# A change to a kernel

A Trainium2 kernel in Tile. Each change is traced through the code before it is run; then its result is given, and at the end why.

## The inputs

From the reference program:

~~~python
kernel_name = 'mk_sandwich_d1_jaxref_r8_2bfc5d'
~~~

The reference program's inputs, by name, type and shape:

~~~text
L0_attn_x: float32 [8, 512, 128]
L0_attn_wq: float32 [1, 128, 128]
L0_attn_wk: float32 [1, 128, 128]
L0_attn_wv: float32 [1, 128, 128]
L0_attn_wo: float32 [1, 128, 128]
L0_ffn_g1: float32 [128]
L0_ffn_g2: float32 [128]
L0_ffn_w_down: float32 [128, 64]
L0_ffn_wq: float32 [64, 64]
L0_ffn_wk: float32 [64, 64]
L0_ffn_wv: float32 [64, 64]
L0_ffn_w_up: float32 [64, 128]
L0_ffn_router_w: float32 [128, 8]
L0_ffn_w1: float32 [8, 128, 256]
L0_ffn_w2: float32 [8, 256, 128]
L0_ffn_w3: float32 [8, 128, 256]
~~~

## The kernel

This version passes the check below. Parts that the changes do not touch are left out, as marked.

~~~python
from contextlib import ExitStack
import concourse.bass as bass
import concourse.tile as tile
from concourse import mybir
from concourse.masks import make_identity
from concourse._compat import with_exitstack
F32 = mybir.dt.float32
BF16 = mybir.dt.bfloat16
I32 = mybir.dt.int32
AF = mybir.ActivationFunctionType
ALU = mybir.AluOpType
# ... lines 12 to 18 stand in the diff
    ctx: ExitStack,
    tc: tile.TileContext,
    x: bass.AP,
    a_wq: bass.AP,
    a_wk: bass.AP,
    a_wv: bass.AP,
    a_wo: bass.AP,
    g1: bass.AP,
    g2: bass.AP,
    w_down: bass.AP,
    f_wq: bass.AP,
    f_wk: bass.AP,
    f_wv: bass.AP,
    w_up: bass.AP,
    router_w: bass.AP,
    w1: bass.AP,
    w2: bass.AP,
    w3: bass.AP,
    rope_a: bass.AP,
    rope_f: bass.AP,
    out: bass.AP,
):
    nc = tc.nc
    B, T, D = x.shape
    NT = T // P
# ... lines 44 to 50 stand in the diff
    GT = GB * NT
    const = ctx.enter_context(tc.tile_pool(name="const", bufs=1))
    keep = ctx.enter_context(tc.tile_pool(name="keep", bufs=1))
# ... lines 54 to 59 stand in the diff
            psum[name] = stack.enter_context(
                tc.tile_pool(name=f"ps_{name}_{n}", bufs=n, space=bass.MemoryType.PSUM)
            )
    def wide(name):
        return psum["wide"].tile([P, 2, 512], F32, tag="wide", name=name)
    def bank(name):
        return psum["bank"].tile([P, 512], F32, tag="bank", name=name)
    x_all = keep.tile([P, B * NT, D], F32, name="x_all")
    for b in range(B):
        nc.sync.dma_start(
            out=x_all[:, b * NT : (b + 1) * NT, :],
            in_=x[b].rearrange("(t p) d -> p t d", p=P),
        )
    wqk = const.tile([P, 2, 2, D], F32, name="wqk")
    for i, w in enumerate((a_wq, a_wk)):
        nc.scalar.dma_start(out=wqk[:, i, 0, :], in_=w[0])
        nc.scalar.dma_start(out=wqk[:, i, 1, 0 : D // 2], in_=w[0][:, D // 2 : D])
        nc.scalar.dma_start(out=wqk[:, i, 1, D // 2 : D], in_=w[0][:, 0 : D // 2])
    ropea = const.tile([P, 2, T], F32, name="ropea")
    nc.scalar.dma_start(out=ropea, in_=rope_a)
    wv = const.tile([P, D], F32, name="wv")
    nc.scalar.dma_start(out=wv, in_=a_wv[0])
    wo = const.tile([P, D], F32, name="wo")
    nc.scalar.dma_start(out=wo, in_=a_wo[0])
    wdown = const.tile([P, L], F32, name="wdown")
    nc.gpsimd.dma_start(out=wdown, in_=w_down)
    wqkv = const.tile([L, 3, L], F32, name="wqkv")
    for i, w in enumerate((f_wq, f_wk, f_wv)):
        nc.gpsimd.dma_start(out=wqkv[:, i, :], in_=w)
    wup = const.tile([L, D], F32, name="wup")
    nc.gpsimd.dma_start(out=wup, in_=w_up)
    wr = const.tile([P, E], F32, name="wr")
    nc.gpsimd.dma_start(out=wr, in_=router_w)
    g1c = const.tile([P, 1], F32, name="g1c")
    nc.gpsimd.dma_start(out=g1c, in_=g1.rearrange("(p o) -> p o", o=1))
    g2c = const.tile([P, 1], F32, name="g2c")
    nc.gpsimd.dma_start(out=g2c, in_=g2.rearrange("(p o) -> p o", o=1))
    ropef = const.tile([P, NT, 2, HD], F32, name="ropef")
    nc.gpsimd.dma_start(out=ropef, in_=rope_f.rearrange("(t p) s d -> p t s d", p=P))
    w1s = const.tile([P, E, F], F32, name="w1s")
    w3s = const.tile([P, E, F], F32, name="w3s")
    w2s = const.tile([P, E, FC, D], F32, name="w2s")
    for s in range(2):
        es = slice(s * E // 2, (s + 1) * E // 2)
        nc.sync.dma_start(out=w1s[:, es, :], in_=w1[es].rearrange("e d f -> d e f"))
        nc.sync.dma_start(out=w3s[:, es, :], in_=w3[es].rearrange("e d f -> d e f"))
        nc.sync.dma_start(
            out=w2s[:, es, :, :], in_=w2[es].rearrange("e (c f) d -> f e c d", f=P)
        )
    ident = const.tile([P, P], F32, name="ident")
# ... lines 110 to 148 stand in the diff
    half = const.tile([P, 2 * GT], F32, name="half")
    nc.gpsimd.memset(half, -0.5)
    def root(x, tag):
        n = x.shape[1]
        y = stat.tile([P, n], F32, tag=f"root_{tag}", name=f"root_{tag}")
        nc.gpsimd.tensor_tensor(y, x, half[:, :n], ALU.pow)
        return y
    def moments(src, n0, tag, n=NT):
        st = stat.tile([P, n, 6], F32, tag="bnst", name=f"bnst_{tag}_{n0}")
        mv = stat.tile([P, n, 2], F32, tag=f"mv_{tag}", name=f"mv_{tag}_{n0}")
        for i in range(n):
            nc.vector.bn_stats(st[:, i, :], src[:, n0 + i, :])
# ... lines 161 to 163 left out
    def ln_stats(src, n0, tag, n=NT):
        mv = moments(src, n0, tag, n)
        ve = stat.tile([P, n], F32, tag="ve", name=f"ve_{tag}_{n0}")
        nc.vector.tensor_scalar(ve, mv[:, :, 1], EPS, None, ALU.add)
        return mv, root(ve, tag)
    def ln_apply(dst, src, st, i):
        mv, rstd = st
        nc.vector.tensor_scalar(
            dst, src, mv[:, i, 0:1], rstd[:, i : i + 1], ALU.subtract, ALU.mult
        )
    def rms_stats(src, n0, tag, n=NT):
        ss = stat.tile([P, n], F32, tag="ss", name=f"ss_{tag}_{n0}")
        for i in range(n):
            sq = work.tile([P, D], F32, tag="sq", name=f"sq_{tag}_{n0}_{i}", bufs=1)
            nc.scalar.activation(
                sq, src[:, n0 + i, :], AF.Square, accum_out=ss[:, i : i + 1]
            )
        ve = stat.tile([P, n], F32, tag="ve", name=f"vr_{tag}_{n0}")
        nc.vector.tensor_scalar(ve, ss, 1.0 / D, EPS, ALU.mult, ALU.add)
        return root(ve, tag)
    def transposed(src, name, rows=P):
        ps = bank(name)
# ... lines 186 to 191 stand in the diff
        nc.gpsimd.tensor_scalar(d, d, -1.0, None, ALU.mult)
        return d
    x_stats, h_scale = {}, {}
    def stats_x(batches):
        st = ln_stats(x_all, batches[0] * NT, "x", len(batches) * NT)
        for i, b in enumerate(batches):
            x_stats[b] = st[0][:, i * NT : (i + 1) * NT, :], st[1][:, i * NT : (i + 1) * NT]
    class Wide:
        def __init__(self, b):
            self.b = b
            self.tiles = slice(b * NT, (b + 1) * NT)
            self.probs, self.roped = [], []
        def norm(self):
            b = self.b
            mv, rstd = x_stats.pop(b)
            shift = minus_product(mv[:, :, 0], rstd, "shift_x", f"shift_x_{b}")
            self.xn = work.tile([P, NT, D], F32, tag="xn", name=f"xn_{b}")
            for t in range(NT):
                nc.scalar.activation(
                    self.xn[:, t, :],
# ... lines 212 to 216 left out
        def turn(self):
            ps = transposed(self.xn, f"xnT_ps_{self.b}")
            self.xnT = work.tile([P, T], F32, tag="xnT", name=f"xnT_{self.b}")
            nc.scalar.copy(self.xnT, ps)
        def project(self, i):
            b = self.b
            pq = wide(f"pq_{b}_{i}")
            for s in range(2):
                nc.tensor.matmul(pq[:, s, :], wqk[:, i, s, :], self.xnT, start=True, stop=True)
            two = deep.tile([P, 2, T], F32, tag="pk", name=f"two_{b}_{i}", bufs=5)
            nc.vector.tensor_tensor(two, pq, ropea, ALU.mult)
            r = work.tile([P, T], F32, tag=f"roped{i}", name=f"roped_{b}_{i}", bufs=1)
            nc.gpsimd.tensor_tensor(r, two[:, 0, :], two[:, 1, :], ALU.add)
            self.roped.append(r)
        def values(self):
            pv = bank(f"pv_{self.b}")
            for t in range(NT):
# ... lines 234 to 240 stand in the diff
            self.v = work.tile([P, NT, D], F32, tag="v", name=f"v_{self.b}")
            nc.scalar.copy(self.v, pv.rearrange("p (t d) -> p t d", d=D))
        def scores(self, half):
            b = self.b
            q, k = self.roped
            if half == 0:
                self.sums = work.tile([P, NT], F32, tag="sums", name=f"sums_{b}")
            sc = wide(f"sc_{b}_{half}")
            for i in range(2):
# ... lines 250 to 256 stand in the diff
                nmax = deep.tile([P, 1], F32, tag="nmax", name=f"nmax_{b}_{t}")
                nc.vector.tensor_reduce(nmax, sc[:, i, :n], AX.X, ALU.max, negate=True)
                p = deep.tile([P, T], F32, tag="p", name=f"p_{b}_{t}")
                nc.scalar.activation(
                    p[:, :n],
                    sc[:, i, :n],
                    AF.Exp,
                    bias=nmax,
                    accum_out=self.sums[:, t : t + 1],
                )
# ... lines 267 to 312 stand in the diff
        def norm_result(self):
            self.r = ln_stats(h_all, self.b * NT, "r")
            self.shift = minus_product(
                self.r[0][:, :, 0], self.r[1], "shift_r", f"shift_r_{self.b}"
            )
        def add_result(self):
            n0 = self.b * NT
            for t in range(NT):
                nc.scalar.activation(
                    h_all[:, n0 + t, :],
                    h_all[:, n0 + t, :],
# ... lines 324 to 327 left out
        def add(self):
            nc.gpsimd.tensor_tensor(
                x_all[:, self.tiles, :], x_all[:, self.tiles, :], h_all[:, self.tiles, :], ALU.add
            )
        def norm_sum(self):
# ... lines 333 to 335 left out
            nc.vector.tensor_scalar(ve[:, :NT], mv[:, :, 1], EPS, None, ALU.add)
            nc.vector.tensor_scalar(ve[:, NT:], mv[:, :, 1], 1.0 + EPS, EPS**2, ALU.mult, ALU.add)
            kept = keep.tile([P, 2, 2 * NT], F32, name=f"h_scale_{b}")
            nc.gpsimd.tensor_tensor(kept[:, 0, :], ve, half[:, : 2 * NT], ALU.pow)
            for i in range(2):
                at = slice(i * NT, (i + 1) * NT)
                nc.gpsimd.tensor_tensor(kept[:, 1, at], mv[:, :, 0], kept[:, 0, at], ALU.mult)
            nc.gpsimd.tensor_scalar(kept[:, 1, :], kept[:, 1, :], -1.0, None, ALU.mult)
            h_scale[b] = kept
    def split(thirds, x, shape, tag, name, bufs):
        a, b, c = thirds
        nc.gpsimd.tensor_copy(a, x)
        r = work.tile(shape, F32, tag=tag, name=name, bufs=bufs)
        nc.gpsimd.tensor_tensor(r, x, a, ALU.subtract)
        yield
        nc.gpsimd.tensor_copy(b, r)
        nc.gpsimd.tensor_tensor(c, r, b, ALU.subtract)
    made = {}
    def scaled(dst, b, t, i):
        nc.gpsimd.tensor_scalar(
            dst,
            x_all[:, b * NT + t, :],
            h_scale[b][:, 0, i + t : i + t + 1],
            h_scale[b][:, 1, i + t : i + t + 1],
# ... lines 360 to 513 stand in the diff
            for j, pair in parts:
                n = T - j * P
                for i in range(2):
# ... lines 517 to 528 stand in the diff
                [P, 2, T], F32, tag="pk", name=f"pk_{self.name}_{parts[0][0]}_{parts[0][1]}", bufs=5
            )
            c = 0
# ... lines 532 to 551 stand in the diff
                    vpads[self.g][:, j, h, :],
                    self.p[j, h // 2][:, h % 2, :],
                    start=(self.g == 0 and j == 0),
# ... lines 555 to 564 stand in the diff
        pn8 = pn.rearrange("p (n d) -> p n d", d=2 * HD)
        rinv = work.tile([P, NT * H], F32, tag="frinv", name=f"frinv_{b}")
        nc.vector.reciprocal(rinv, pn8[:, :, HD])
        o_nat = work.tile([P, NT, L], F32, tag="o_nat", name=f"o_nat_{b}", bufs=1)
        nc.vector.tensor_tensor(
            o_nat.rearrange("p t (h d) -> p (t h) d", d=HD),
            pn8[:, :, 0:HD],
            rinv.unsqueeze(2).to_broadcast([P, NT * H, HD]),
            ALU.mult,
        )
# ... lines 575 to 583 stand in the diff
        for t in range(NT):
            nc.tensor.matmul(
                pu[:, t * P : (t + 1) * P], onT[:, t * P : (t + 1) * P], wup, start=True, stop=True
            )
        n = slice(b * NT, (b + 1) * NT)
        nc.vector.tensor_tensor(
            h_all[:, n, :], h_all[:, n, :], pu.rearrange("p (t d) -> p t d", d=D), ALU.add
        )
    def route(gr):
        n0 = gr * GT
        rs = rms_stats(h_all, n0, "t", GT)
        yield
        logits = work.tile([P, GT, E], F32, tag="logits", name=f"logits_{gr}")
        for bb in range(GB):
            b = gr * GB + bb
            ts = work.tile([P, NT, D], F32, tag="xn", name=f"ts_{b}")
            for t in range(NT):
                i = bb * NT + t
                nc.vector.tensor_scalar(
                    ts[:, t, :], h_all[:, n0 + i, :], rs[:, i : i + 1], None, ALU.mult
                )
            yield
            ps = transposed(ts, f"tT_ps_{b}")
            nc.scalar.activation(tT_all[:, b, :], ps, AF.Copy, scale=g2c)
            yield
            pl = bank(f"pl_{b}")
            for t in range(NT):
                nc.tensor.matmul(
                    pl[:, t * E : (t + 1) * E],
                    tT_all[:, b, t * P : (t + 1) * P],
                    wr,
                    start=True,
                    stop=True,
                )
            nc.vector.tensor_copy(
                logits[:, bb * NT : (bb + 1) * NT, :],
                pl[:, : NT * E].rearrange("p (t e) -> p t e", e=E),
# ... lines 621 to 627 stand in the diff
            return a.unsqueeze(2).to_broadcast([P, GT, E])
        orders = order.unsqueeze(1).to_broadcast([P, GT, E])
        tt, red = nc.vector.tensor_tensor, nc.vector.tensor_reduce
        top = one("top")
        red(top, logits, AX.X, ALU.max)
        tt(logits, logits, spread(top), ALU.subtract)
        probs = tmp("probs")
        nc.scalar.activation(probs, logits, AF.Exp)
        yield
        total = one("total")
        red(total, probs, AX.X, ALU.add)
        rtotal = one("rtotal")
        nc.vector.reciprocal(rtotal, total)
        tt(probs, probs, spread(rtotal), ALU.mult)
        def first_of_largest(src, n):
            m = one(f"m{n}")
            red(m, src, AX.X, ALU.max)
            eq = tmp("eq")
            tt(eq, src, spread(m), ALU.is_equal)
            tt(eq, eq, orders, ALU.mult)
# ... lines 648 to 652 left out
        yield
        m1, oh1 = first_of_largest(probs, 1)
        yield
        rest = tmp("rest")
        nc.vector.scalar_tensor_tensor(rest, oh1, -2.0, probs, ALU.mult, ALU.add)
        m2, oh2 = first_of_largest(rest, 2)
        yield
        tt(oh1, oh1, oh2, ALU.add)
        tt(oh1, oh1, probs, ALU.mult)
        tt(m1, m1, m2, ALU.add)
        rm = one("rm")
        nc.vector.reciprocal(rm, m1)
        tt(gate_all[:, n0 : n0 + GT, :], oh1, spread(rm), ALU.mult)
    def experts(b):
        def hidden(e):
            hid = deep.tile([P, FC, T], F32, tag="pk", name=f"hid_{b}_{e}", bufs=5)
            for c in range(FC):
                ph = wide(f"ph_{b}_{e}_{c}")
# ... lines 671 to 678 left out
                sil = deep.tile([P, T], F32, tag="p", name=f"sil_{b}_{e}_{c}")
                nc.scalar.activation(sil, ph[:, 0, :], AF.Silu)
                nc.vector.tensor_tensor(hid[:, c, :], sil, ph[:, 1, :], ALU.mult)
            return hid
        def collect(e, hid):
            py = bank(f"py_{b}_{e}")
# ... lines 685 to 693 left out
            for t in range(NT):
                n = b * NT + t
                nc.vector.scalar_tensor_tensor(
# ... lines 697 to 700 left out
                    ALU.mult,
                    ALU.add,
                )
        pending = None
        for e in range(E):
            hid = hidden(e)
            if pending is not None:
# ... lines 708 to 710 left out
    def finish(b):
        st = ln_stats(h_all, b * NT, "o", NT)
        y = work.tile([P, NT, D], F32, tag="xn", name=f"y_{b}")
        for t in range(NT):
            ln_apply(y[:, t, :], h_all[:, b * NT + t, :], st, t)
        nc.gpsimd.tensor_tensor(y, y, x_all[:, b * NT : (b + 1) * NT, :], ALU.add)
        nc.sync.dma_start(out=out[b].rearrange("(t p) d -> p t d", p=P), in_=y)
    side, later = [], []
    def step(tasks):
        while tasks:
            try:
                next(tasks[0])
                return True
            except StopIteration:
                tasks.pop(0)
    def aside():
        step(side) or step(later)
    N = B * NG
    units = [Unit(n) for n in range(N)]
# ... lines 730 to 812 stand in the diff
            w = batches[b - 2] if 0 <= b - 2 < B else None
            if nxt:
                nxt.norm()
            if w:
                w.norm_result()
            if u:
                u.project(0)
            if w:
                w.add_result()
            if v:
                v.turn_probs(0)
                v.turn_probs(1)
            if w:
# ... lines 826 to 831 stand in the diff
            if u:
# ... lines 833 to 873 stand in the diff
    for _ in route(1):
        pass
    for b in range(1, B):
        experts(b)
        finish(b - 1)
    finish(B - 1)
_INS = [
    "L0_attn_x",
    "L0_attn_wq",
    "L0_attn_wk",
    "L0_attn_wv",
# ... lines 885 to 898 left out
def _tables(length, width, head):
    import numpy as np
    f = np.float32
    pos = np.arange(length, dtype=f)
    half = width // 2
    freq = np.power(f(10000.0), -np.arange(half, dtype=f) / f(half)).astype(f)
    rad = (freq[:, None] * pos[None, :]).astype(f)
    cos, sin = np.cos(rad), np.sin(rad)
    mult = f(width ** (-0.5))
    rope_a = np.stack([np.concatenate([cos, cos]), np.concatenate([-sin, sin])], axis=1) * mult
    inv = (f(1.0) / np.power(f(10000.0), np.arange(0, head, 2, dtype=f) / f(head))).astype(f)
# ... lines 910 to 913 left out
    return np.ascontiguousarray(rope_a, dtype=f), np.ascontiguousarray(rope_f, dtype=f)
def kernel(**inputs):
# ... lines 916 to 918 left out
    from concourse import mybir as _mybir
    from concourse.bass_utils import run_bass_kernel_spmd as _run
    nc = _bacc.Bacc("TRN2", target_bir_lowering=False, num_devices=1)
    arrays, args = {}, []
    _, length, width = inputs["L0_attn_x"].shape
    rope_a, rope_f = _tables(length, width, inputs["L0_ffn_wq"].shape[0] // 16)
    given = [(name, inputs[name]) for name in _INS] + [("rope_a", rope_a), ("rope_f", rope_f)]
    for name, value in given:
        a = _np.ascontiguousarray(value)
        arrays[f"in_{name}_dram"] = a
        args.append(nc.dram_tensor(f"in_{name}_dram", a.shape, _mybir.dt.from_np(a.dtype), kind="ExternalInput").ap())
    for i, (shape, dtype) in enumerate(_OUTS):
        dt = _mybir.dt.from_np(_np.dtype(dtype))
        args.append(nc.dram_tensor(f"out_{i}_dram", shape, dt, kind="ExternalOutput").ap())
# ... lines 933 to 937 left out
~~~

## The check

Each version is built for the chip and then run in the instruction-level simulator with its race detector on. The run must end, and the outputs must be finite and agree with the reference within bounds. A version can fail by a data race, a semaphore race, a deadlock, NaN or inf, wrong values, a read of memory that it has not written, or a refusal by the build. The simulator fills memory that was never written with NaN and refuses most reads of bytes that still belong to an earlier tile. Tile gives a tile its slot at its first write; tiles of one tag take their slots in the order in which the code first writes them, while other ready work may be reordered; a deadlock over slots is found when the kernel is built. The race detector takes semaphore waits and drains, with what follows from them, as order. Queue order serves between TensorE's matmuls and transposes, except in the row-tile case below; on another engine it does not order a compute instruction's write after an earlier compute instruction's read, whatever the distance. It also counts as data races, when nothing orders them, two engines on one PSUM bank and 32-partition quadrant, reads included; two matmuls from different row tiles of one tiling mode into one bank and quadrant; and two Pool instructions in which different Q7 cores both read or both write the same 16 partitions, the cores being counted from each operand's start partition. A wait on an engine's compute instruction covers its earlier compute instructions. Most reads of SBUF or PSUM bytes last written under another tensor's name are refused, padding included.

## Change 1, to the kernel above

~~~diff
--- before.py
+++ after.py
@@ -12,7 +12,6 @@
 AX = mybir.AxisListType
 P = 128
 EPS = 1e-5
-NEG = -1e30
 NEG_BF = -(2.0**100)
 @with_exitstack
 def kernel_body(
@@ -44,7 +43,7 @@
     L = w_down.shape[1]
     H, HD, HP = 16, 4, 32
     NG = H // 4
-    HR, S9 = 64, 9 * HD
+    HR, S3, S9 = P // 2, 3 * HD, 9 * HD
     E, _, F = w1.shape
     FC = F // P
     GB = B // 2
@@ -54,6 +53,7 @@
     work = ctx.enter_context(tc.tile_pool(name="work", bufs=2))
     deep = ctx.enter_context(tc.tile_pool(name="deep", bufs=4))
     stat = ctx.enter_context(tc.tile_pool(name="stat", bufs=2))
+    dram = ctx.enter_context(tc.tile_pool(name="dram", bufs=1, space=bass.MemoryType.DRAM))
     psum = {}
     def banks(stack, **bufs):
         for name, n in bufs.items():
@@ -110,39 +110,51 @@
     make_identity(nc, ident)
     ident_bf = const.tile([P, P], BF16, name="ident_bf")
     nc.vector.tensor_copy(ident_bf, ident)
-    def causal(name, dtype, fill, queries_on_partitions):
-        m = const.tile([P, P], dtype, name=name)
+    mask_a = const.tile([P, P], BF16, name="mask_a")
+    nc.gpsimd.memset(mask_a, 0.0)
+    nc.gpsimd.affine_select(
+        out=mask_a,
+        in_=mask_a,
+        compare_op=ALU.is_ge,
+        fill=NEG_BF,
+        base=0,
+        pattern=[[-1, P]],
+        channel_multiplier=1,
+    )
+    def half_masks(name, sign):
+        m = const.tile([P, 2, P], BF16, name=name)
         nc.gpsimd.memset(m, 0.0)
-        sign = 1 if queries_on_partitions else -1
-        nc.gpsimd.affine_select(
-            out=m,
-            in_=m,
-            compare_op=ALU.is_ge,
-            fill=fill,
-            base=0,
-            pattern=[[-sign, P]],
-            channel_multiplier=sign,
-        )
+        for i in range(2):
+            for h in range(2):
+                at = m[i * HR : (i + 1) * HR, h, :]
+                nc.gpsimd.affine_select(
+                    out=at,
+                    in_=at,
+                    compare_op=ALU.is_ge,
+                    fill=NEG_BF,
+                    base=sign * HR * h,
+                    pattern=[[-sign, P]],
+                    channel_multiplier=sign,
+                )
         return m
-    mask_a = causal("mask_a", F32, NEG, True)
-    mask_q = causal("mask_q", BF16, NEG_BF, True)
-    mask_k = causal("mask_k", BF16, NEG_BF, False)
+    mask_q = half_masks("mask_q", -1)
+    mask_k = half_masks("mask_k", 1)
     order = const.tile([P, E], F32, name="order")
     for e in range(E):
         nc.gpsimd.memset(order[:, e : e + 1], float(E - e))
-    fills = []
-    def ring(name, n, width, dtype, ones):
-        pads = []
-        for i in range(n):
-            pad = keep.tile([P, NT, 4, width], dtype, name=f"{name}{i}")
-            fills.append((pad, 0.0))
-            if ones(i) is not None:
-                fills.append((pad[:, :, :, ones(i)], 1.0))
-            pads.append(pad)
-        return pads
-    qpads = ring("qpad", 3, HR, BF16, lambda i: None)
-    kpads = ring("kpad", 2, HR, BF16, lambda i: slice(S9, S9 + 3))
-    vpads = ring("vpad", NG, HP, F32, lambda i: slice(i * 2 * HD + HD, i * 2 * HD + HD + 1))
+    q_rows, k_rows = [], []
+    for i in range(2):
+        q_rows.append(keep.tile([P, H // 2, T], BF16, name=f"q_rows{i}"))
+        rows = keep.tile([P, H // 2, T], BF16, name=f"k_rows{i}")
+        for h in range(2):
+            nc.vector.memset(rows[h * HR + HP : (h + 1) * HR], 1.0)
+        k_rows.append(rows)
+    vpads = []
+    for i in range(NG):
+        pad = keep.tile([P, NT, 4, HP], F32, name=f"vpad{i}")
+        nc.vector.memset(pad, 0.0)
+        nc.vector.memset(pad[:, :, :, i * 2 * HD + HD : i * 2 * HD + HD + 1], 1.0)
+        vpads.append(pad)
     h_all = keep.tile([P, B * NT, D], F32, name="h_all")
     tT_all = keep.tile([P, B, T], F32, name="tT_all")
     gate_all = keep.tile([P, B * NT, E], F32, name="gate_all")
@@ -186,6 +198,15 @@
         for t in range(NT):
             nc.tensor.transpose(ps[:rows, t * P : (t + 1) * P], src[:, t, :], ident)
         return ps
+    wvo = const.tile([P, D], F32, name="wvo")
+    def fuse_projections():
+        ps = bank("wvo_ps")
+        nc.tensor.transpose(ps[:, :P], wv, ident)
+        wvT = work.tile([P, D], F32, tag="sq", name="wvT", bufs=1)
+        nc.scalar.copy(wvT, ps[:, :P])
+        ps = bank("wvo_ps2")
+        nc.tensor.matmul(ps[:, :P], wvT, wo, start=True, stop=True)
+        nc.scalar.copy(wvo, ps[:, :P])
     def minus_product(a, b, tag, name):
         d = stat.tile([P, b.shape[1]], F32, tag=tag, name=name)
         nc.gpsimd.tensor_tensor(d, a, b, ALU.mult)
@@ -234,7 +255,7 @@
                 nc.tensor.matmul(
                     pv[:, t * P : (t + 1) * P],
                     self.xnT[:, t * P : (t + 1) * P],
-                    wv,
+                    wvo,
                     start=True,
                     stop=True,
                 )
@@ -250,7 +271,7 @@
                 t = 2 * half + i
                 n = (t + 1) * P
                 nc.tensor.matmul(sc[:, i, :n], q[:, t * P : n], k[:, :n], start=True, stop=False)
-                nc.tensor.matmul(sc[:, i, t * P : n], ident, mask_a, start=False, stop=True)
+                nc.tensor.matmul(sc[:, i, t * P : n], ident_bf, mask_a, start=False, stop=True)
             for i in range(2):
                 t = 2 * half + i
                 n = (t + 1) * P
@@ -267,46 +288,35 @@
                 self.probs.append(p)
         def turn_probs(self, t):
             b = self.b
+            n, at = (t + 1) * P, t * (t + 1) // 2 * P
             if t == 0:
-                self.pT = work.tile([P, NT, T], F32, tag="pT", name=f"pT_{b}", bufs=1)
+                self.pT = work.tile([P, 10 * P], F32, tag="pT", name=f"pT_{b}", bufs=1)
             ps = bank(f"pT_ps_{b}_{t}")
             for j in range(t + 1):
                 nc.tensor.transpose(
                     ps[:, j * P : (j + 1) * P], self.probs[t][:, j * P : (j + 1) * P], ident
                 )
-            dst = self.pT[:, 0 : t + 1, t * P : (t + 1) * P]
-            src = ps.rearrange("p (j c) -> p j c", c=P)[:, 0 : t + 1, :]
             if t < 2:
-                nc.vector.tensor_copy(dst, src)
+                nc.vector.tensor_copy(self.pT[:, at : at + n], ps[:, :n])
             else:
-                nc.scalar.copy(dst, src)
+                nc.scalar.copy(self.pT[:, at : at + n], ps[:, :n])
         def weigh(self):
-            po = bank(f"po_{self.b}")
-            for j in range(NT):
-                nc.tensor.matmul(
-                    po[:, j * P :],
-                    self.v[:, j, :],
-                    self.pT[:, j, j * P :],
-                    start=(j == 0),
-                    stop=(j == NT - 1),
-                )
-            self.oT = work.tile([P, T], F32, tag="oT", name=f"oT_{self.b}")
-            nc.scalar.copy(self.oT, po)
+            self.pr = bank(f"pr_{self.b}")
+            for t in range(NT):
+                for j in range(t + 1):
+                    at = (t * (t + 1) // 2 + j) * P
+                    nc.tensor.matmul(
+                        self.pr[:, t * P : (t + 1) * P],
+                        self.pT[:, at : at + P],
+                        self.v[:, j, :],
+                        start=(j == 0),
+                        stop=(j == t),
+                    )
             self.rinv = work.tile([P, NT], F32, tag="rinv", name=f"rinv_{self.b}")
             nc.vector.reciprocal(self.rinv, self.sums)
-        def result(self):
-            pr = bank(f"pr_{self.b}")
-            for t in range(NT):
-                nc.tensor.matmul(
-                    pr[:, t * P : (t + 1) * P],
-                    self.oT[:, t * P : (t + 1) * P],
-                    wo,
-                    start=True,
-                    stop=True,
-                )
             nc.vector.tensor_tensor(
                 h_all[:, self.tiles, :],
-                pr.rearrange("p (t d) -> p t d", d=D),
+                self.pr.rearrange("p (t d) -> p t d", d=D),
                 self.rinv.unsqueeze(2).to_broadcast([P, NT, D]),
                 ALU.mult,
             )
@@ -360,154 +370,177 @@
             ALU.mult,
             ALU.add,
         )
+    wqk4 = const.tile([L, 2, 2, HD, H], F32, name="wqk4")
+    rope4 = const.tile([P, 2, T], F32, name="rope4")
+    def prepare():
+        for s in range(2):
+            for i in range(2):
+                for d in range(HD):
+                    nc.gpsimd.tensor_copy(
+                        wqk4[:, s, i, d, :].rearrange("l (g c) -> l c g", g=NG),
+                        wqkv[:, i, :].rearrange("l (c g d) -> l c g d", g=NG, d=HD)[
+                            :, :, :, d ^ s
+                        ],
+                    )
+            yield
+        wide4 = work.tile([P, NT * 2, P], F32, tag="two4", name="rope_wide", bufs=1)
+        for i in range(2):
+            nc.vector.tensor_copy(
+                wide4[:, :, i * L : (i + 1) * L].rearrange("p n (d h) -> p n d h", h=H),
+                ropef.rearrange("p t s d -> p (t s) d").unsqueeze(3).to_broadcast(
+                    [P, NT * 2, HD, H]
+                ),
+            )
+            yield
+        for s in range(2):
+            ps = transposed(wide4[:, s::2, :], f"rope_ps_{s}")
+            nc.scalar.copy(rope4[:, s, :], ps)
+            yield
     def ffn_front(b):
-        hs = work.tile([P, NT, D], F32, tag="xn", name=f"hs_{b}")
+        hs = work.tile([P, NT, D], F32, tag="hs", name=f"hs_{b}", bufs=1)
         for t in range(NT):
             scaled(hs[:, t, :], b, t, NT)
-            yield
+            if t % 2:
+                yield
         ps = transposed(hs, f"hT_ps_{b}")
-        hT = work.tile([P, T], F32, tag="xnT", name=f"hT_{b}")
+        hT = work.tile([P, T], F32, tag="hT", name=f"hT_{b}", bufs=1)
         nc.scalar.activation(hT, ps, AF.Copy, scale=g1c)
         yield
         pc = bank(f"pc_{b}")
         nc.tensor.matmul(pc[:L, :], wdown, hT, start=True, stop=True)
-        cT = work.tile([L, T], F32, tag="cT", name=f"cT_{b}")
+        cT = work.tile([L, T], F32, tag="cT", name=f"cT_{b}", bufs=1)
         nc.scalar.copy(cT, pc[:L, :])
         yield
-        pw = wide(f"pqkv_{b}").rearrange("p a (c n) -> p (a c) n", c=2)
+        pqk = wide(f"pqk_{b}")
+        for s in range(2):
+            nc.tensor.matmul(
+                pqk[:, s, :],
+                wqk4[:, s].rearrange("l i d h -> l (i d h)"),
+                cT,
+                start=True,
+                stop=True,
+            )
+        two = work.tile([P, 2, T], F32, tag="two4", name=f"two4_{b}", bufs=1)
+        nc.vector.tensor_tensor(two, pqk, rope4, ALU.mult)
+        yield
+        pv = bank(f"pvs_{b}")
         for t in range(NT):
             nc.tensor.matmul(
-                pw[:, t, : 3 * L],
+                pv[:, t * L : (t + 1) * L],
                 cT[:, t * P : (t + 1) * P],
-                wqkv.rearrange("p a n -> p (a n)"),
+                wqkv[:, 2, :],
                 start=True,
                 stop=True,
             )
-        qk = pw[:, :, : 2 * L].rearrange("p t (h d) -> p t h d", d=HD)
-        straight = work.tile([P, NT, 2 * H, HD], F32, tag="straight", name=f"straight_{b}", bufs=1)
-        nc.vector.tensor_tensor(
-            straight,
-            qk,
-            ropef[:, :, 0, :].unsqueeze(2).to_broadcast([P, NT, 2 * H, HD]),
-            ALU.mult,
+        vs = work.tile([P, NT, H, HD], F32, tag="vs", name=f"vs_{b}", bufs=3)
+        nc.scalar.copy(vs, pv[:, : NT * L].rearrange("p (t h d) -> p t h d", h=H, d=HD))
+        rot = work.tile([P, T], F32, tag="hs", name=f"rot_{b}", bufs=1)
+        nc.gpsimd.tensor_tensor(rot, two[:, 0, :], two[:, 1, :], ALU.add)
+        yield
+        thirds = work.tile([P, 3, T], BF16, tag="thirds", name=f"thirds_{b}", bufs=1)
+        yield from split(
+            [thirds[:, i, :] for i in range(3)], rot, [P, T], "hT", f"left_{b}", 1
         )
-        crossed = work.tile([P, NT, 2 * H, HD], F32, tag="crossed", name=f"crossed_{b}", bufs=1)
-        for i in range(2):
-            nc.vector.tensor_tensor(
-                crossed[:, :, :, i::2],
-                qk[:, :, :, 1 - i :: 2],
-                ropef[:, :, 1, i::2].unsqueeze(2).to_broadcast([P, NT, 2 * H, HD // 2]),
-                ALU.mult,
-            )
-        vs = work.tile([P, NT, H, HD], F32, tag="vs", name=f"vs_{b}")
-        nc.scalar.copy(vs, pw[:, :, 2 * L : 3 * L].rearrange("p t (h d) -> p t h d", d=HD))
-        yield
-        rot = straight
-        nc.gpsimd.tensor_tensor(rot, straight, crossed, ALU.add)
-        yield
-        thirds = work.tile([P, NT, 2 * H, 5 * HD], BF16, tag="thirds", name=f"thirds_{b}")
-        yield from split(
-            [thirds[:, :, :, i * HD : (i + 1) * HD] for i in range(3)],
-            rot,
-            [P, NT, 2 * H, HD],
-            "crossed",
-            f"left_{b}",
-            1,
-        )
-        yield
-        nc.gpsimd.tensor_copy(
-            thirds[:, :, H : 2 * H, 3 * HD : 5 * HD], thirds[:, :, H : 2 * H, 0 : 2 * HD]
-        )
-        made[b] = thirds, vs
+        q_dram = dram.tile([3, HD, H, T], BF16, name=f"q_dram_{b}")
+        k_dram = dram.tile([5, HD, H, T], BF16, name=f"k_dram_{b}")
+        for dst, src in (
+            (q_dram, thirds[:L]),
+            (k_dram[0:3], thirds[L:]),
+            (k_dram[3:5], thirds[L:, 0:2, :]),
+        ):
+            nc.sync.dma_start(out=dst.rearrange("a d h t -> (d h) a t"), in_=src)
+        made[b] = q_dram, k_dram, vs
+        yield
+    def load_rows(b):
+        q_dram, k_dram = made[b][0:2]
+        for r in range(3):
+            for rows, src in (
+                (q_rows[b % 2], q_dram),
+                (k_rows[b % 2], k_dram[r : r + 3]),
+            ):
+                halves = src.rearrange("a d (p i) t -> i (a d) p t", i=2)
+                for i in range(2):
+                    at = i * HR + r * S3
+                    nc.sync.dma_start(out=rows[at : at + S3], in_=halves[i])
     class Unit:
         def __init__(self, n):
             self.b, self.g = divmod(n, NG)
             self.n = n
             self.name = f"{self.b}_{self.g}"
+            self.q, self.k = q_rows[self.b % 2], k_rows[self.b % 2]
             self.p = {}
             self.sc = {}
-        def rows(self, pad, first, step):
-            for r in range(3):
-                nc.gpsimd.tensor_copy(
-                    pad[:, :, :, r * 3 * HD : (r + 1) * 3 * HD],
-                    made[self.b][0][
-                        :, :, first + self.g : first + H : NG, r * step : r * step + 3 * HD
-                    ],
-                )
-        def queries(self):
-            self.qpad = qpads[self.n % len(qpads)]
-            self.rows(self.qpad, 0, 0)
-        def keys(self):
-            self.kpad = kpads[self.n % len(kpads)]
-            self.rows(self.kpad, H, HD)
         def values(self):
             nc.gpsimd.tensor_copy(
                 vpads[self.g][:, :, :, self.g * 2 * HD : self.g * 2 * HD + HD],
-                made[self.b][1][:, :, self.g :: NG, :],
-            )
-        def turned(self, pad, tag, engine, bufs):
-            ps = psum["bank"].tile([P, 2, T], BF16, tag="bank", name=f"{tag}_{self.name}_ps")
-            for pair in range(2):
-                for t in range(NT):
-                    nc.tensor.transpose(
-                        ps[:, pair, t * P : (t + 1) * P],
-                        pad[:, t, 2 * pair : 2 * pair + 2, :].rearrange("p h r -> p (h r)"),
-                        ident_bf,
-                    )
-            sb = deep.tile([P, 2, T], BF16, tag=tag, name=f"{tag}_{self.name}", bufs=bufs)
-            if engine is nc.scalar:
-                nc.scalar.copy(sb, ps)
-            else:
-                nc.vector.tensor_copy(sb, ps)
-            return sb
-        def turn_q(self):
-            self.qT = self.turned(self.qpad, "qT", nc.vector, 2)
-            self.nm = work.tile([P, NT, 4], F32, tag="nm", name=f"nm_{self.name}")
-        def turn_k(self):
-            self.kT = self.turned(self.kpad, "kT", nc.scalar, 3)
-        def turn_m(self):
-            self.mT = self.turned(self.qpad, "mT", nc.scalar, 2)
+                made[self.b][2][:, :, self.g :: NG, :],
+            )
+        def mask(self, out, which, i):
+            at = slice(i * HR, (i + 1) * HR)
+            for h in range(2):
+                nc.tensor.matmul(
+                    out[:, :, h * HR : (h + 1) * HR],
+                    which[at, h, :],
+                    ident_bf[at, at].unsqueeze(1).to_broadcast([HR, out.shape[1], HR]),
+                    start=False,
+                    stop=(h == 1),
+                )
         def rowwise(self, t, pairs):
-            n = (t + 1) * P
+            n, w = (t + 1) * P, len(pairs)
+            if t == NT - 1 and 0 in pairs:
+                self.nm = work.tile([P, 2, 2, NT], F32, tag="nm", name=f"nm_{self.name}")
             sc = self.sc[t, pairs] = wide(f"sm_{self.name}_{t}_{pairs[0]}")
             for c, pair in enumerate(pairs):
                 for i in range(2):
                     at = slice(i * HR, i * HR + S9)
                     nc.tensor.matmul(
                         sc[:, i, c * n : (c + 1) * n],
-                        self.qT[at, pair, t * P : n],
-                        self.kT[at, pair, :n],
+                        self.q[at, 2 * self.g + pair, t * P : n],
+                        self.k[at, 2 * self.g + pair, :n],
                         start=(c == 0),
                         stop=False,
                     )
+            for i in range(2):
+                blocks = sc[:, i, : w * n].rearrange("p (c n) -> p c n", n=n)
+                self.mask(blocks[:, :, t * P :], mask_q, i)
         def highest(self, t, pairs):
             n, w = (t + 1) * P, len(pairs)
             sc = self.sc.pop((t, pairs))
-            for i in range(2):
-                nc.tensor.matmul(
-                    sc[:, i, : w * n].rearrange("p (c n) -> p c n", n=n)[:, :, t * P : n],
-                    ident_bf,
-                    mask_q.unsqueeze(1).to_broadcast([P, w, P]),
-                    start=False,
-                    stop=True,
-                )
             nc.vector.tensor_reduce(
-                self.nm[:, t, :].rearrange("p (c i) -> p i c", i=2)[:, :, pairs[0] : pairs[0] + w],
+                self.nm[:, :, pairs[0] : pairs[0] + w, t],
                 sc[:, :, : w * n].rearrange("p i (c n) -> p i c n", n=n),
                 AX.X,
                 ALU.max,
                 negate=True,
             )
         def lower(self):
+            self.m3 = work.tile([P, 2, 3, 2, NT], BF16, tag="m3", name=f"m3_{self.name}")
             for _ in split(
-                [self.qpad[:, :, :, S9 + i] for i in range(3)],
+                [self.m3[:, :, k] for k in range(3)],
                 self.nm,
-                [P, NT, 4],
+                [P, 2, 2, NT],
                 "nmr",
                 f"nmr_{self.name}",
                 2,
             ):
                 pass
+        def turn_m(self):
+            n = 2 * 3 * 2 * NT
+            ps = psum["bank"].tile([P, 2, T], BF16, tag="bank", name=f"m3T_{self.name}_ps")
+            nc.tensor.transpose(
+                ps[:n, 0, :P], self.m3.rearrange("p i k c t -> p (i k c t)"), ident_bf
+            )
+            m3T = work.tile([n, P], BF16, tag="m3T", name=f"m3T_{self.name}")
+            nc.vector.tensor_copy(m3T, ps[:n, 0, :P])
+            for i in range(2):
+                for k in range(3):
+                    at, row = (3 * i + k) * 2 * NT, i * HR + S9 + k
+                    nc.sync.dma_start(
+                        out=self.q[row : row + 1, 2 * self.g : 2 * self.g + 2, :].rearrange(
+                            "r p (t c) -> r (p t) c", c=P
+                        ),
+                        in_=m3T[at : at + 2 * NT, :],
+                    )
         def columnwise(self, parts):
             sc = self.sc[parts] = wide(f"sT_{self.name}_{parts[0][0]}_{parts[0][1]}")
             c = 0
@@ -517,12 +550,16 @@
                     at = slice(i * HR, i * HR + S9 + 3)
                     nc.tensor.matmul(
                         sc[:, i, c : c + n],
-                        self.kT[at, pair, j * P : (j + 1) * P],
-                        self.mT[at, pair, j * P :],
+                        self.k[at, 2 * self.g + pair, j * P : (j + 1) * P],
+                        self.q[at, 2 * self.g + pair, j * P :],
                         start=(c == 0),
                         stop=False,
                     )
+                last = c
                 c += n
+            for i in range(2):
+                blocks = sc[:, i, : last + P].rearrange("p (c n) -> p c n", n=P)
+                self.mask(blocks[:, :: max(last // P, 1), :], mask_k, i)
         def weights(self, parts):
             sc = self.sc.pop(parts)
             p = deep.tile(
@@ -532,20 +569,11 @@
             for j, pair in parts:
                 last, c = c, c + T - j * P
                 self.p[j, pair] = p[:, :, last:c]
-            blocks = sc[:, :, : last + P].rearrange("p i (c n) -> p i c n", n=P)
-            for i in range(2):
-                nc.tensor.matmul(
-                    blocks[:, i, :: max(last // P, 1), :],
-                    ident_bf,
-                    mask_k.unsqueeze(1).to_broadcast([P, len(parts), P]),
-                    start=False,
-                    stop=True,
-                )
             nc.scalar.activation(p[:, :, :c], sc[:, :, :c], AF.Exp, scale=HD**-0.5)
         def weigh(self, j):
             if (self.g, j) == (0, 0):
                 made[self.b] += (psum["po"].tile([P, T], F32, tag="po", name=f"po_{self.b}"),)
-            po = made[self.b][2]
+            po = made[self.b][3]
             for h in range(4):
                 nc.tensor.matmul(
                     po[h * HP : (h + 1) * HP, j * P :],
@@ -555,10 +583,11 @@
                     stop=(self.g == NG - 1 and j == 2),
                 )
     def ffn_back(b):
-        po = made.pop(b)[2]
-        oT = work.tile([P, T], F32, tag="oT", name=f"foT_{b}")
+        po = made.pop(b)[3]
+        oT = work.tile([P, T], F32, tag="oT", name=f"foT_{b}", bufs=1)
         nc.scalar.copy(oT, po)
-        yield
+        return back_steps(b, oT)
+    def back_steps(b, oT):
         pn = bank(f"pn_{b}")
         for t in range(NT):
             nc.tensor.transpose(pn[:, t * P : (t + 1) * P], oT[:, t * P : (t + 1) * P], ident)
@@ -575,9 +604,10 @@
         yield
         for t in range(NT):
             scaled(h_all[:, b * NT + t, :], b, t, 0)
-            yield
+            if t % 2:
+                yield
         ps = transposed(o_nat, f"onT_ps_{b}", rows=L)
-        onT = work.tile([L, T], F32, tag="cT", name=f"onT_{b}")
+        onT = work.tile([L, T], F32, tag="cT", name=f"onT_{b}", bufs=1)
         nc.scalar.copy(onT, ps[:L, :])
         yield
         pu = bank(f"pu_{b}")
@@ -621,7 +651,7 @@
             )
             yield
         def tmp(tag):
-            return work.tile([P, GT, E], F32, tag=tag, name=f"{tag}_{gr}")
+            return work.tile([P, GT, E], F32, tag=tag, name=f"{tag}_{gr}", bufs=1)
         def one(tag):
             return work.tile([P, GT], F32, tag=tag, name=f"{tag}_{gr}")
         def spread(a):
@@ -730,83 +760,58 @@
     def period(n):
         def of(i):
             return units[i] if 0 <= i < N else None
-        before, u, v, w = of(n - 1), of(n), of(n + 1), of(n + 2)
+        before, u, nxt, v = of(n - 1), of(n), of(n + 1), of(n + 2)
         A, C, AC = (0,), (1,), (0, 1)
-        if u and u.g == 2 and u.b + 2 < B:
+        if u and u.g == 0 and 0 < u.b < B - 1:
+            load_rows(u.b + 1)
+        if u and u.g == 1 and u.b + 2 < B:
             side.append(ffn_front(u.b + 2))
-        if v:
-            v.rowwise(3, A)
-            v.highest(3, A)
-        if w:
-            w.values()
-            w.queries()
-        if before:
-            before.weigh(1)
-            before.weigh(3)
-        aside()
-        if u:
-            u.turn_m()
-        if v:
-            v.rowwise(3, C)
-            v.highest(3, C)
+        def both(t, pairs, parts):
+            if v:
+                v.rowwise(t, pairs)
+            if u and parts:
+                u.columnwise(parts)
+            if v:
+                v.highest(t, pairs)
+            if u and parts:
+                u.weights(parts)
+        both(3, A, ((0, 0),))
         if before:
             before.weigh(2)
             if before.g == NG - 1:
-                side.insert(0, ffn_back(before.b))
+                side.append(ffn_back(before.b))
                 if before.b == GB - 1:
                     later.append(route(0))
-        aside()
+        yield
+        both(3, C, ((0, 1),))
+        if nxt:
+            nxt.turn_m()
+        yield
+        both(2, A, ((1, 0), (3, 0)))
+        if u:
+            u.values()
+            u.weigh(0)
+        yield
+        both(2, C, ((1, 1), (3, 1)))
+        yield
+        both(1, AC, ((2, 0), (2, 1)))
+        if u:
+            u.weigh(1)
+            u.weigh(3)
+        yield
+        both(0, AC, None)
         if v:
-            v.rowwise(2, A)
-        if u:
-            u.columnwise(((0, 0),))
-            u.weights(((0, 0),))
-        if v:
-            v.highest(2, A)
-        if w:
-            w.keys()
-        aside()
-        if v:
-            v.rowwise(2, C)
-        if u:
-            u.columnwise(((0, 1),))
-            u.weights(((0, 1),))
-        if v:
-            v.highest(2, C)
-        if w:
-            w.turn_q()
-        aside()
-        if v:
-            v.rowwise(1, AC)
-        if u:
-            u.columnwise(((1, 0), (3, 0)))
-            u.weights(((1, 0), (3, 0)))
-        if v:
-            v.highest(1, AC)
-        aside()
-        if v:
-            v.rowwise(0, AC)
-        if u:
-            u.columnwise(((1, 1), (3, 1)))
-            u.weights(((1, 1), (3, 1)))
-        if v:
-            v.highest(0, AC)
             v.lower()
-        if w:
-            w.turn_k()
-        aside()
-        if u:
-            u.columnwise(((2, 0), (2, 1)))
-            u.weights(((2, 0), (2, 1)))
-            u.weigh(0)
-        aside()
+        yield
     def wide_attention():
         batches = [Wide(b) for b in range(B)]
         for g in ([0], [1]):
             stats_x(g)
         batches[0].norm()
         batches[0].turn()
+        fuse_projections()
         for b in range(B + 2):
+            yield b
             u = batches[b] if b < B else None
             nxt = batches[b + 1] if b + 1 < B else None
             v = batches[b - 1] if 0 <= b - 1 < B else None
@@ -826,6 +831,7 @@
                 w.add()
             if u:
                 u.project(1)
+            yield b
             if v:
                 v.turn_probs(2)
                 v.turn_probs(3)
@@ -833,41 +839,47 @@
                 u.values()
             if w:
                 w.norm_sum()
+            yield b
             if v:
                 v.weigh()
             if b + 2 < B:
                 stats_x([b + 2])
             if u:
                 u.scores(0)
+            yield b
             if nxt:
                 nxt.turn()
             if u:
                 u.scores(1)
-            if v:
-                v.result()
-            for f in fills[3 * b : 3 * b + 3]:
-                nc.gpsimd.memset(*f)
-            if b >= B - 1:
-                for _ in range(5):
-                    step(side)
+            yield b
+    def front_and_rows(b):
+        yield from ffn_front(b)
+        load_rows(b)
     with tc.manual_schedule():
-        side.append(ffn_front(0))
-        side.append(ffn_front(1))
+        steps = wide_attention()
+        setup = [prepare()]
+        side += [front_and_rows(0), front_and_rows(1)]
+        first = [period(-2)]
         with ExitStack() as stage:
             banks(stage, wide=2, bank=4)
-            wide_attention()
+            for b in steps:
+                if b > B:
+                    break
+                if b < 3:
+                    step(setup)
+                else:
+                    step(side) or step(first)
+            while step(side) or step(first):
+                pass
     banks(ctx, wide=3, bank=1, po=1)
     with tc.manual_schedule():
-        while 0 not in made:
-            step(side)
-        for w in units[:1]:
-            w.values()
-            w.queries()
-            w.keys()
-            w.turn_q()
-            w.turn_k()
-        for n in range(-1, N + 1):
-            period(n)
+        for _ in period(-1):
+            next(steps, None)
+        for _ in steps:
+            pass
+        for n in range(N + 1):
+            for _ in period(n):
+                aside()
         while side or later:
             aside()
     experts(0)
~~~

### Trace

1. Hunks in order.
- `NEG` goes. `HR, S3, S9 = P // 2, 3 * HD, 9 * HD` gives 64, 12, 36.
- A DRAM pool `dram` is added.
- `mask_a` becomes BF16. `mask_q` and `mask_k` become [128, 2, 128], built by four partial `affine_select` calls each.
- The `ring` pads become `q_rows` and `k_rows` [128, 8, 512] BF16, plus `vpads`.
- `wvo` is a fused value/output weight. `pT` is packed to 10 blocks, and `oT` and `result` disappear.
- `prepare` fills `wqk4` and `rope4`. `ffn_front` produces transposed Q and K, which go through DRAM.
- `load_rows` fills the row tiles. `rowwise` and `columnwise` read them and call `mask`. `turn_m` sends row maxima by DMA.
- `ffn_back` copies `po` at once. `tmp` takes `bufs=1`. `period` becomes a generator, and the driver interleaves steps.

2. Masks. With sign -1 the kept condition is -64h - c + p >= 0, where c is the partition inside the half and p the free index. In `mask`, the output is sum over k of which[k,h,p]*ident[k,col], so row p, column h*64+col receives the mask entry (col, h, p). For `mask_q` that keeps key <= query. With sign +1 it keeps query >= key, as `columnwise` needs. This takes the channel number from the slice's start; the Trainium skill does not say how `affine_select` counts it.

3. Do Pool cores collide here? The i=1 slices start at partition 64, so by the check's counting cores 0-3 write partitions 64-127, where the whole-tile `memset` used cores 4-7. The `memset` of the same `m` is a true dependency, and Tile supplies its semaphore. The next whole-tile `memset`, of `mask_k`, touches other bytes than the last `mask_q` select and has no data dependency on it. Read literally, the check's rule names partitions and not bytes. Whether the builder orders such a pair is not printed. This stays open as a possible B.

4. Row tiles. Head i uses rows i*64 to i*64+35 (or +38) and writes `sc[:, i, ...]`, one bank per i. `mask` for i contracts rows i*64 to i*64+63 into that same bank. K of 36, 39 and 64 are all 64-row tiles at the same position, so no bank of one `sc` tile receives two row tiles. `start=(c == 0)` clears the bank once; the second block finds clear bits and overwrites; the mask then accumulates. The Trainium skill's PSUM page describes exactly that use of `first_mm`.

5. Block indices. `((0,0),)`: last=0, step 1, one block. `((1,0),(3,0))`: n=384 and 128, last=384, step 3 gives blocks 0 and 3. `((2,0),(2,1))`: last=256, step 2 gives 0 and 2. For `rowwise`, t=3 has w*n=512, t=1 has 2*256, t=0 has 2*128. All fit one bank.

6. Fused value path. `wvT` is wv transposed, so `matmul(ps, wvT, wo)` is wv @ wo. `pT` offsets are t(t+1)/2 blocks: 0, 1, 3, 6, ending at 10. `weigh` reads the block at that offset plus j. Each query group t completes before the next `start`, so clearing bits harms no open sum. `self.sums` is complete before `reciprocal`. The `result` call goes with its definition.

7. Head layout. `wqk4` reorders source head c*4+g to g*4+c, and `d ^ s` gives the rotated partner. Output partition is i*64 + d*16 + h. `wide4` index t*2+s, sliced `s::2`, gives four token tiles, whose transpose matches `rope4`'s row order. `load_rows` splits h into (p, i), hence p = 2g + c//2, which is `2 * self.g + pair`.

8. Are all row bytes written? `load_rows` writes rows 0-35 and 64-99 for all eight pairs. `k_dram` order is 0,1,2,0,1, so r gives (0,1,2), (1,2,0), (2,0,1), as the old pads did. K rows 36-38 and 100-102 hold 1.0 from the memset of 32-63 and 96-127; the later DMA overwrites only 32-35 and 96-99. Q rows 36-38 and 100-102 come from `turn_m`. Rows 39-63 are never contracted.

9. `turn_m`. `m3` flattens to ((i*3+k)*2+c)*4+t, 48 rows; `at = (3*i+k)*8` selects eight rows of 128. The destination view is [1, 8, 128] and the source [8, 128]: equal element counts, partition as dim 0 on both sides. The transpose output is BF16 into a BF16 PSUM tile, which the PSUM page allows. Whether the builder objects to the extra unit dimension is not shown.

10. Order of units. `period(-2)`: v=unit 0 runs `rowwise`, `highest` and `lower`, nothing else. `period(-1)`: `turn_m` for unit 0 and rowwise for unit 1. `period(0)`: columnwise of unit 0, `turn_m` of 1, rowwise of 2. At u=(b,0), `load_rows(b+1)` reuses the tiles of b-1, whose columnwise ended in the previous period; rowwise for b+1 begins two periods later. `made[b+1]` was queued at (b-1, 1), with 18 side steps before use. No missing key follows.

11. Stage change. The loop breaks on b=B+1, whose remaining work (`norm_result`, `add_result`, `add`, `norm_sum`) uses no PSUM. `steps` stays referenced, so it resumes in `period(-1)`. `prepare` needs six yields and gets up to fifteen before any `ffn_front` runs. Batch 0's `h_scale` is made at b=2, batch 1's at b=3, before their fronts.

12. Slots. Side tasks run one at a time, so `hs`/`rot`, `hT`/`left` and `cT`/`onT` with one buffer never nest across tasks; inside a task, each reuse follows the last reader. `po`'s copy is issued before the next batch's `weigh(0)`. Each `both` holds at most two of three `wide` slots. Stage two uses 6+1+1=8 banks. For `tmp`, the body lines of `first_of_largest` that create the one-hot are left out and not guessed at. DRAM round trips pass through pool tiles, so Tile holds their reads for the writes' semaphores. The SBUF total cannot be formed: the rows add 32 KiB, while removed pads, `qT`/`kT`/`mT` and smaller buffers give back a similar amount.

13. Weighing. No wrong index, unwritten operand or slot cycle was found. Among the open places are the Pool slices starting at partition 64 (step 3) and the unit dimension in the DMA of step 9. The riskiest new access is the columnwise read of Q rows 36-38, closed by `out=self.q[row : row + 1, ...]` in `turn_m`, one period ahead. A pass is the likelier outcome, with a Pool data race as the main alternative.

Verdict before the run: it passes the check (chance of passing: 60 in 100).

### Result

The version passed the check. It also gave the right result on a Trainium2 chip.

## Why change 1 passed

A near version deadlocked:

~~~text
DeadlockException: Deadlock detected!
Tile vs_2_1991 (needed by I-1992, InstTensorCopy from kernel.py::437) is waiting for a slot of tag 'vs' of pool 'work' (bufs=2); all of that tag's slots are held by vs_0_798, vs_1_1131.
Tile m3T_0_3_ps_2039 (needed by I-2040, InstMatmult from kernel.py::531) is waiting for a slot of tag 'bank' of pool 'ps_bank_1' (bufs=1); all of that tag's slots are held by pvs_2_1986.
If the tiles on a line above must be live at the same time, raise bufs= for their tag or give some of them another tag.
  line 946, in kernel: with _tile.TileContext(nc) as tc:
~~~

From that version to this one:

~~~diff
--- before.py
+++ after.py
@@ -13,5 +13,4 @@
 P = 128
 EPS = 1e-5
-NEG = -1e30
 NEG_BF = -(2.0**100)
 @with_exitstack
@@ -112,5 +111,5 @@
     ident_bf = const.tile([P, P], BF16, name="ident_bf")
     nc.vector.tensor_copy(ident_bf, ident)
-    mask_a = const.tile([P, P], F32, name="mask_a")
+    mask_a = const.tile([P, P], BF16, name="mask_a")
     nc.gpsimd.memset(mask_a, 0.0)
     nc.gpsimd.affine_select(
@@ -118,5 +117,5 @@
         in_=mask_a,
         compare_op=ALU.is_ge,
-        fill=NEG,
+        fill=NEG_BF,
         base=0,
         pattern=[[-1, P]],
@@ -273,5 +272,5 @@
                 n = (t + 1) * P
                 nc.tensor.matmul(sc[:, i, :n], q[:, t * P : n], k[:, :n], start=True, stop=False)
-                nc.tensor.matmul(sc[:, i, t * P : n], ident, mask_a, start=False, stop=True)
+                nc.tensor.matmul(sc[:, i, t * P : n], ident_bf, mask_a, start=False, stop=True)
             for i in range(2):
                 t = 2 * half + i
@@ -434,5 +433,5 @@
                 stop=True,
             )
-        vs = work.tile([P, NT, H, HD], F32, tag="vs", name=f"vs_{b}")
+        vs = work.tile([P, NT, H, HD], F32, tag="vs", name=f"vs_{b}", bufs=3)
         nc.scalar.copy(vs, pv[:, : NT * L].rearrange("p (t h d) -> p t h d", h=H, d=HD))
         rot = work.tile([P, T], F32, tag="hs", name=f"rot_{b}", bufs=1)
@@ -485,9 +484,9 @@
                     ident_bf[at, at].unsqueeze(1).to_broadcast([HR, out.shape[1], HR]),
                     start=False,
-                    stop=True,
+                    stop=(h == 1),
                 )
         def rowwise(self, t, pairs):
             n, w = (t + 1) * P, len(pairs)
-            if not self.p and t == NT - 1:
+            if t == NT - 1 and 0 in pairs:
                 self.nm = work.tile([P, 2, 2, NT], F32, tag="nm", name=f"nm_{self.name}")
             sc = self.sc[t, pairs] = wide(f"sm_{self.name}_{t}_{pairs[0]}")
@@ -653,5 +652,5 @@
             yield
         def tmp(tag):
-            return work.tile([P, GT, E], F32, tag=tag, name=f"{tag}_{gr}")
+            return work.tile([P, GT, E], F32, tag=tag, name=f"{tag}_{gr}", bufs=1)
         def one(tag):
             return work.tile([P, GT], F32, tag=tag, name=f"{tag}_{gr}")
~~~

The easiest place to break is the lifetime of `vs`. `side.append(ffn_front(u.b + 2))` runs at `u.g == 1`, so the front for batch 2 starts in `period(1)`. Its sixth side step, the last of that period's six, makes `pvs_2` and copies it to `vs_2`. At that point `vs_0` is still needed: `u.values()` reads `made[self.b][2]` for unit 0_3 only in `period(3)`. `vs_1` is waiting for batch 1. Three tiles are live, and `bufs=3` holds them.

The near version left the pool default, `bufs=2`. Its message reports this chain: `vs_2_1991` waits while `vs_0_798` and `vs_1_1131` hold both slots. `pvs_2_1986`, unread, keeps the only `bank` slot, so `m3T_0_3_ps_2039` waits too. That transpose belongs to `nxt.turn_m()` in `period(2)`, which the code writes before the `values()` call that would free `vs_0`. That call shares no data with the transpose, and the message does not print what holds it back; the code's order, kept under `tc.manual_schedule()`, is the inferred link that closes the cycle.

The deciding rule, that a tile waits for a free slot of its tag and the build refuses a cycle, comes from the message and the check's text; three live tiles come from the code. The near version produced no program for a chip.

The trace in hindsight. The forecast was right, but no step closed the decisive risk. Step 12 checked `hs`, `hT`, `cT`, `po` and `wide` and passed over `vs`, where two slots deadlock and three do not. Step 10's counts hold: three periods of six side steps make 18.

Recounts agree: 48 rows in `m3`, 10 blocks in `pT`, 32 KiB of row tiles, eight banks, six yields in `prepare` against fifteen.

The result settles step 3's doubt for the checker: no Pool race was reported. It also settles step 9's, since the build accepted the unit dimension. Step 2's channel count, guessed from the slice start, fits the right values. Step 12 left the SBUF total open and the one-hot lines unseen; the build found space.

To carry over. When a side task prepares a batch two ahead, count the tiles of each tag from first write to last reader across periods. If they exceed `bufs`, see whether the blocked copy also holds a scarce PSUM slot that work before that last reader needs.
